# A change to a kernel

A Trainium2 kernel in raw Bass. Each change is traced through the code before it is run; then its result is given, and at the end why.

## The inputs

The reference program's inputs, by name, type and shape:

~~~text
x: float32 [32, 128, 256]
ctx_1024: float32 [32, 128, 256]
g_xattn: float32 [1]
g_ffn: float32 [1]
L0_xattn_wq_w: float32 [256, 256]
L0_xattn_wq_b: float32 [256]
L0_xattn_wk_w: float32 [256, 256]
L0_xattn_wk_b: float32 [256]
L0_xattn_wv_w: float32 [256, 256]
L0_xattn_wv_b: float32 [256]
L0_xattn_dense_w: float32 [256, 256]
L0_xattn_dense_b: float32 [256]
L0_ffn_router_w: float32 [256, 14]
L0_ffn_w1: float32 [14, 256, 512]
L0_ffn_b1: float32 [14, 512]
L0_ffn_w2: float32 [14, 512, 256]
L0_ffn_b2: float32 [14, 256]
~~~

## The kernel

This version passes the check below. Parts that the changes do not touch are left out, as marked.

~~~python
from contextlib import ExitStack
import numpy as np
import concourse.bass as bass
from concourse import mybir
P = 128
B = 32
D = 256
DC = D // P
H = 16
DH = D // H
HQ = 4
QUADS = H // HQ
# ... lines 13 to 16 left out
E = 14
F = 512
FC = F // P
TOK = B * P
# ... lines 21 to 26 stand in the diff
EPS = 1e-5
NO_TOKEN = TOK
# ... lines 29 to 34 stand in the diff
UPW = B2_AT + D
F32 = mybir.dt.float32
BF16 = mybir.dt.bfloat16
F16 = mybir.dt.float16
I32 = mybir.dt.int32
ALU = mybir.AluOpType
ACT = mybir.ActivationFunctionType
AX_X = mybir.AxisListType.X
CONST_COLS = {}
def build_constants():
# ... lines 45 to 47 left out
    blocks = {
        "ident": (p == j),
        "later": np.where((np.arange(RT)[None, :] > p % RT) | (p % RT == RT - 1), NEG, 0.0),
        "rows_of": np.concatenate(
            [np.where(p % RT < RT - 1, j == RT * g + p % RT, j < RT * g) for g in range(P // RT)], axis=1),
# ... lines 53 to 58 stand in the diff
    at = 0
    for name, block in blocks.items():
        CONST_COLS[name] = (at, at + block.shape[1])
        at += block.shape[1]
    return np.concatenate([np.asarray(b, dtype=np.float32) for b in blocks.values()], axis=1)
# ... lines 64 to 67 left out
        self.slot = k % 4
        self.par = k % 2
        self.round = i + k // 4
        self.static = isinstance(i, int)
    def ok(self, last=B - 1):
        return not self.static or 0 <= self.n <= last
    def back(self, k):
        return Batch(self.i, self.k - k)
def wait(eng, sem, value):
    if isinstance(value, int) and value <= 0:
        return
    eng.wait_ge(sem, value)
def run_steps(eng, step, deepest=9):
    first = -(-deepest // 4)
# ... lines 82 to 88 left out
def flamingo_kernel(nc, x, ctxt, gates, wq, wk, wv, wd, bqk, bv, bd, rw, w1b, w2, consts, out):
    token_rows = nc.dram_tensor("token_rows", [TOK + P, ROW], F32, kind="Internal").ap()
    token_names = nc.dram_tensor("token_names", [NAMES, 2], I32, kind="Internal").ap()
    x_view = x.rearrange("b s d -> s b d")
    out_rows = out.rearrange("b s d -> (b s) d")
    with ExitStack() as ctx:
        def sb(name, shape, dt=F32):
            return ctx.enter_context(nc.sbuf_tensor(name, shape, dt))
        def sem(name):
            return ctx.enter_context(nc.semaphore(name))
        w_ring = sb("w_ring", [P, R, UPW])
        W2 = sb("W2", [P, E, FC, D])
        C = sb("C", [P, consts.shape[1]])
        def const(name):
            a, b = CONST_COLS[name]
            return C[:, a:b]
        ident = const("ident")
# ... lines 106 to 108 left out
        ones_bf = sb("ones_bf", [P, P], BF16)
        rows = sb("rows", [P, 4, ROW])
# ... lines 111 to 114 left out
        onehot = sb("onehot", [P, 2, E], BF16)
        pair_seen = sb("pair_seen", [P, E], BF16)
        seen = sb("seen", [P, E], BF16)
# ... lines 118 to 132 left out
        stats2 = sb("stats2", [P, 4, 6])
        moments2 = sb("moments2", [P, 4, 2])
# ... lines 135 to 140 left out
        taken = [0]
        def part(n):
            taken[0] += n
            assert taken[0] <= ARENA, taken
            return arena[:, taken[0] - n:taken[0]]
# ... lines 146 to 163 left out
        probs_t = part(QUADS * HQ * P).rearrange("p (q v s) -> p q v s", q=QUADS, v=HQ)
        rinv_rep = part(D)
        rinv_t = part(D)
# ... lines 167 to 194 stand in the diff
        v_w_loaded = sem("v_w_loaded")
        out_w_loaded = sem("out_w_loaded")
        experts_loaded = sem("experts_loaded")
# ... lines 198 to 238 left out
        x2_ready = sem("x2_ready")
        stats2_done = sem("stats2_done")
        moments2_ready = sem("moments2_ready")
# ... lines 242 to 248 left out
        seen_ready = sem("seen_ready")
        pos_ready = sem("pos_ready")
        row_stored = [sem(f"row_stored{r}") for r in range(4)]
# ... lines 252 to 255 left out
        vector_waits = sem("vector_waits")
        counts_done = sem("counts_done")
        table_step = sem("table_step")
        slot_columns = sem("slot_columns")
        slot_lines = sem("slot_lines")
        scalar_waits = sem("scalar_waits")
        tables_ready = sem("tables_ready")
        rows_fetched = [sem(f"rows_fetched{r}") for r in range(R)]
        fetch_named = sem("fetch_named")
        gx_transposed = sem("gx_transposed")
        gx_ready = sem("gx_ready")
        hid_done = sem("hid_done")
        hid_t_ready = sem("hid_t_ready")
        base_ready = sem("base_ready")
        up_loaded = [sem(f"up_loaded{r}") for r in range(R)]
        y_done = sem("y_done")
        out_ready = sem("out_ready")
        idx_ready = sem("idx_ready")
        out_stored = [sem(f"out_stored{r}") for r in range(R)]
        block = ctx.enter_context(nc.Block())
        @block.sync
        def _(sp):
            def hold(sem_, value):
                wait(sp, sem_, value)
                if not isinstance(value, int):
                    sp.sem_inc(load_waits, 1)
            def load(b):
# ... lines 283 to 287 left out
                sp.dma_start(c_in[:, b.slot, :, :].rearrange("p c s -> p (c s)"),
                             ctxt[:, bass.ds(b.n, 1), :].rearrange("p b n -> p (b n)")
                             ).then_inc(c_loaded[b.slot], 16)
# ... lines 291 to 296 stand in the diff
                if t.static and t.n == 0:
                    sp.dma_start(C[:, :], consts).then_inc(consts_loaded, 16)
                    for dst, src, loaded in ((wk_sb, wk, qk_w_loaded), (wq_sb, wq, qk_w_loaded), (wv_sb, wv, v_w_loaded),
                                             (wd_sb, wd, out_w_loaded), (rw_sb, rw, out_w_loaded)):
                        sp.dma_start(dst, src).then_inc(loaded, 16)
                b = t.back(7)
                if b.ok():
                    store(b)
# ... lines 305 to 321 stand in the diff
        @block.gpsimd
        def _(pool):
            done = [0]
            def link(ins):
                done[0] += 1
                ins.then_inc(setup_pool, 1)
                pool.wait_ge(setup_pool, done[0])
# ... lines 329 to 340 left out
            def hold(sem_, value):
                wait(pool, sem_, value)
                if not isinstance(value, int):
                    pool.sem_inc(pool_waits, 1)
# ... lines 345 to 348 left out
            def scatter_name(b):
                pool.indirect_dma_start(
                    out=token_names, out_offset=bass.IndirectOffsetOnAxis(ap=pos[:, b.slot:b.slot + 1], axis=0),
                    in_=name[:, b.slot, :], in_offset=None).then_inc(name_stored[b.slot], 16)
            def mask_keys(n):
                hold(k_ready, n.n + 1)
                hold(scores_ready, n.n - 1)
                for ch in range(DC):
                    ins = pool.tensor_tensor(
                        k_masked[:, n.par, ch, :, :],
                        k_t[:, ch, :].rearrange("p (o s) -> p o s", o=1).to_broadcast([P, HT, P]),
# ... lines 360 to 365 stand in the diff
                    hold(rinv_ready, c.n + 1)
                    hold(mixed_done, t.n - 4)
# ... lines 368 to 379 left out
                first = a2.static and a2.n == 0
# ... lines 381 to 387 left out
                if a2.ok():
                    hold(x_loaded[a2.slot], (a2.round + 1) * 16)
                    hold(x2_ready, a2.n - 3)
                    pool.tensor_tensor(x_biased[:, a2.slot, :], x_in[:, a2.slot, :], resid_bias,
                                       ALU.add).then_inc(x_used, 1)
                if g.ok() and g.par == 1:
                    for b in (g.back(1), g):
                        hold(name_stored[b.slot], b.round * 16 + 16)
                        pool.tensor_copy(name[:, b.slot, 0:1],
                                         const("token")[:, bass.ds(b.n, 1)]).then_inc(token_written, 1)
                    hold(token_written, g.n + 1)
                    hold(pos_ready, g.n + 1)
                    hold(weight_ready, g.n + 1)
                    scatter_name(g.back(1))
                if a2.ok() and not first:
# ... lines 403 to 434 stand in the diff
                pool.wait_ge(out_stored[k], 16 * (SLOTS // R))
        @block.scalar
        def _(act):
            act.dma_start(gate_raw[:, :], gates.to_broadcast([P, 2])).then_inc(small_loaded, 16)
            act.dma_start(bqk_sb, bqk).then_inc(small_loaded, 16)
            act.dma_start(bv_sb, bv).then_inc(small_loaded, 16)
# ... lines 441 to 446 stand in the diff
                    act.wait_ge(max_ready, b.n * 4 + (q + 1))
                    wait(act, probs_transposed, b.n * 4 + (q - 3))
                    for v in range(HQ):
                        h = q * HQ + v
                        ins = act.activation(probs[:, q, v, :], bank[q][:, v * P:(v + 1) * P], ACT.Exp,
                                             bias=negmax[:, b.par, h:h + 1], accum_out=rsum[:, b.par, h:h + 1])
                    ins.then_inc(probs_ready, 1)
                def transposed_probs(n, q):
                    act.wait_ge(probs_transposed, n.n * 4 + (q + 1))
                    wait(act, av_done, n.n)
                    act.activation(probs_t[:, q, :, :].rearrange("p v s -> p (v s)"),
                                   bank[4 + q % 2][:, :], ACT.Copy).then_inc(probs_t_scalar, 1)
# ... lines 459 to 480 left out
                if a.ok():
                    act.wait_ge(v_done, a.n + 1)
                    wait(act, av_done, a.n - 3)
# ... lines 484 to 488 left out
                if b.ok():
                    transposed_probs(b, 2)
# ... lines 491 to 523 stand in the diff
        def _(dve):
            def cast_constants():
# ... lines 526 to 529 left out
                dve.tensor_copy(before_bf[:, :], const("before")).then_inc(consts_cast, 1)
# ... lines 531 to 533 left out
            def fold_gate():
                dve.wait_ge(out_bias_done, 1)
                dve.tensor_tensor(resid_bias, bank[7][:, 0:D], bd_rep, ALU.add).then_inc(bv_spread, 1)
                dve.wait_ge(bv_spread, 2)
# ... lines 538 to 543 stand in the diff
                    dve.wait_ge(scores_ready, b.n + 1)
                    dve.tensor_reduce(negmax[:, b.par, q * HQ:(q + 1) * HQ],
                                      bank[q][:, :].rearrange("p (v k) -> p v k", v=HQ),
                                      axis=AX_X, op=ALU.max, negate=True).then_inc(max_ready, 1)
                def transposed_probs(q):
                    dve.wait_ge(probs_transposed, b.n * 4 + (q + 1))
                    wait(dve, av_done, b.n)
                    dve.tensor_copy(probs_t[:, q, :, :].rearrange("p v s -> p (v s)"),
                                    bank[4 + q % 2][:, :]).then_inc(probs_t_vector, 1)
                def normed(n, dst, src, mom, rs, ready, signal):
# ... lines 554 to 559 stand in the diff
                if h.static and h.n == B - 1:
                    normed(h, rows[:, h.slot, 0:D], rows[:, h.slot, D:2 * D], moments2, rstd2, rstd2_ready, h_ready)
# ... lines 562 to 570 left out
                if c.ok():
                    dve.wait_ge(rinv_t_ready, c.n + 1)
# ... lines 573 to 584 stand in the diff
                        dve.wait_ge(onehot_ready, f.n + 1)
                        ins = dve.tensor_tensor(rank_at[:, :, :],
                                                bank[5][:, RANK:RANK + 2 * E].rearrange("p (r e) -> p r e", r=2),
# ... lines 588 to 591 left out
                    else:
                        dve.sem_inc(mixed_ready, 1)
# ... lines 594 to 597 left out
                if a2.ok():
                    dve.wait_ge(qk_done, a2.n + 1)
                    wait(dve, scores_ready, a2.n - 1)
# ... lines 601 to 608 left out
                if c.ok():
                    dve.wait_ge(dense_done, c.n + 1)
                    dve.wait_ge(x_used, c.n + 1)
# ... lines 612 to 617 stand in the diff
                    wait(dve, rinv_rep_ready, b.n)
                    dve.reciprocal(rinv[:, :], rsum[:, b.par, :]).then_inc(rinv_ready, 1)
                if f.ok() and f.par == 1:
                    base = (f.n - 1) * 4
                    dve.wait_ge(exp_logits_ready, f.n + 1)
                    dve.tensor_reduce(exp_sum[:, :], exp_logits[:, :, :], axis=AX_X,
                                      op=ALU.add).then_inc(route_step, 1)
                    dve.tensor_tensor(pair_seen[:, :], onehot[:, 0, :], onehot[:, 1, :],
                                      ALU.add).then_inc(route_step, 1)
                    dve.wait_ge(mixed_ready, t.n - 3)
                    dve.tensor_tensor(rank_at[:, :, :], rank_at[:, :, :], onehot[:, :, :],
                                      ALU.mult).then_inc(route_step, 1)
# ... lines 630 to 644 left out
                if e.ok() and e.par == 1:
                    pair = logits[:, e.slot - 1:e.slot + 1, :]
                    base = (e.n - 1) * 4
                    dve.wait_ge(mixed_ready, t.n - 3)
                    dve.tensor_reduce(route_max[:, :], pair, axis=AX_X, op=ALU.max).then_inc(route_step, 1)
                    dve.wait_ge(route_step, base + 1)
                    top = route_max[:, :].rearrange("p (r o) -> p r o", o=1).to_broadcast([P, 2, E])
                    dve.tensor_tensor(route_eq[:, :, :], pair, top, ALU.is_equal).then_inc(route_step, 1)
                    dve.tensor_tensor(shifted[:, :, :], pair, top, ALU.subtract).then_inc(shifted_ready, 2)
                    dve.wait_ge(route_step, base + 2)
                    dve.tensor_tensor(route_order[:, :, :], route_eq[:, :, :],
                                      const("first").rearrange("p (o e) -> p o e", o=1).to_broadcast([P, 2, E]),
                                      ALU.mult).then_inc(route_step, 1)
                    dve.wait_ge(route_step, base + 3)
                    dve.tensor_reduce(route_pick[:, :], route_order[:, :, :], axis=AX_X,
                                      op=ALU.max).then_inc(route_step, 1)
                    dve.wait_ge(route_step, base + 4)
# ... lines 662 to 674 stand in the diff
                if a.ok():
# ... lines 676 to 726 stand in the diff
                    slot(k, i * R + k, i)
            for k in range(R):
# ... lines 729 to 734 stand in the diff
                    for half_ in range(DC):
                        at = (k * DC + half_) * P
# ... lines 737 to 788 left out
                if f.ok() and f.par == 1:
                    pe.wait_ge(onehot_ready, f.n + 1)
                    wait(pe, seen_ready, f.n - 1)
                    if not b.ok():
                        pe.wait_ge(mixed_ready, t.n - 4)
                    at = bank[5][:, RANK:RANK + 2 * E]
                    pe.matmul(at, before_bf[:, :], onehot[:, :, :].rearrange("p r e -> p (r e)"),
                              start=True, stop=False)
                    pe.matmul(at[:, E:2 * E], ones_bf[:, :], onehot[:, 0, :], start=False, stop=False)
# ... lines 798 to 803 stand in the diff
                        ins = pe.transpose(bank[5][:, ch * P:(ch + 1) * P], rinv_rep[:, ch * P:(ch + 1) * P], ident)
                if c.ok() or e.ok() or (f.ok() and f.par == 1):
                    ins.then_inc(mixed_done, 1)
                if c.ok():
# ... lines 808 to 813 stand in the diff
                    pe.wait_ge(xh_ready, t.n - 1)
# ... lines 815 to 820 left out
                if c.ok():
# ... lines 822 to 824 left out
                    for ch in range(DC):
# ... lines 826 to 831 stand in the diff
                if a.ok():
                    if a.static and a.n == 0:
# ... lines 834 to 841 left out
                if a1.ok() or h.ok():
# ... lines 843 to 851 left out
                    if h.ok():
# ... lines 853 to 855 left out
                        for ch in range(DC):
# ... lines 857 to 915 stand in the diff
                slot(k, SLOTS - R + k, SLOTS // R - 1, left=R - k)
# ... lines 917 to 956 left out
~~~

## The check

Each version is built for the chip and then run in the instruction-level simulator with its race detector on. The run must end, and the outputs must be finite and agree with the reference within bounds. A version can fail by a data race, a semaphore race, a deadlock, NaN or inf, wrong values, a read of memory that it has not written, or a refusal by the build. The simulator fills memory that was never written with NaN and refuses most reads of bytes that still belong to an earlier tile.

## Change 1, to the kernel above

~~~diff
--- before.py
+++ after.py
@@ -21,6 +21,9 @@
 REGION = TOK + P
 SLOTS = (TOK - E) // P + E
 R = 5
+RING = [0, 1, 2, 0, 1]
+EARLY = 2 * R
+EARLY_BATCHES = 24
 IDLE_ROWS = (SLOTS - TOK // P) * P
 ROW = 2 * D
 NEG = -1.0e9
@@ -29,6 +32,9 @@
 NAMES = E * REGION + IDLE_ROWS
 LOGIT = D
 RANK = LOGIT + 16
+COUNT = RANK + 32
+LINES = COUNT + 16
+ROUND = 1.5 * 2.0 ** 23
 HEAD_OF = [ch * HG + HT * q + v for q in range(QUADS) for ch in range(DC) for v in range(HT)]
 B1_AT = DC * F
 B2_AT = B1_AT + FC
@@ -53,6 +59,7 @@
         "before": (p < j),
         "headmask": (p // DH) % HT == np.arange(HT)[None, :],
         "first": np.broadcast_to(16.0 - e, (P, E)),
+        "next_region": np.broadcast_to(REGION * (e + 1), (P, E)),
         "region": np.broadcast_to(REGION * e, (P, E)),
         "token": P * np.arange(B)[None, :] + p,
     }
@@ -167,28 +174,32 @@
         attn_t = part(D)
         bd_rep = attn_t
         bv_rep = x_biased[:, 3, :].rearrange("p (c s) -> p c s", c=DC)
-        taken[0] = 0
-        g_rows = part(R * ROW).rearrange("p (r n) -> p r n", r=R)
-        g_xt = part(R * D).rearrange("p (r c s) -> p r c s", r=R, c=DC)
-        g_base = part(R * D).rearrange("p (r n) -> p r n", r=R)
-        hid_t = part(R * F).rearrange("p (r c s) -> p r c s", r=R, c=FC)
-        g_out = part(R * D).rearrange("p (r n) -> p r n", r=R)
-        g_name = part(R * 2).bitcast(I32).rearrange("p (r o) -> p r o", o=2)
-        fetch_idx = part(R).bitcast(I32)
-        slot_table = part(2 * P).bitcast(I32)
-        slot_rows = slot_table[:, 0:P]
-        slot_expert = slot_table[:, P:2 * P]
-        slot_names = part(SLOTS * 2).bitcast(I32).rearrange("p (s o) -> p s o", o=2)
-        t_tiles = part(E)
-        t_cum = part(E)
-        t_one = part(E)
-        t_past = part(E)
-        t_start = part(E)
-        t_e = part(1)
-        t_c = part(1)
-        t_row = part(1)
+        g_rows = sb("g_rows", [P, R, ROW])
+        g_xt = sb("g_xt", [P, 3, DC, P])
+        hid_t = sb("hid_t", [P, 3, FC, P])
+        g_out = sb("g_out", [P, R, D])
+        g_name = sb("g_name", [P, R, 2], I32)
+        fetch_idx = sb("fetch_idx", [P, R], I32)
+        slot_names = sb("slot_names", [P, SLOTS, 2], I32)
+        slot_table = sb("slot_table", [P, 2, SLOTS], I32)
+        slot_rows = slot_table[:, 0, :]
+        slot_expert = slot_table[:, 1, :]
+        t_tiles = sb("t_tiles", [P, E])[:, :]
+        t_cum = sb("t_cum", [P, E])[:, :]
+        t_one = sb("t_one", [P, E])[:, :]
+        t_past = sb("t_past", [P, E])[:, :]
+        t_key = sb("t_key", [P, E])[:, :]
+        t_at = sb("t_at", [P, E + 1])[:, :]
+        t_low = sb("t_low", [P, E])[:, :]
+        t_high = sb("t_high", [P, E])[:, :]
+        t_taken = sb("t_taken", [P, E + 1])[:, :]
+        t_round = sb("t_round", [P, E])[:, :]
+        t_key_base = sb("t_key_base", [P, E])[:, :]
+        t_e = sb("t_e", [P, 1])[:, :]
+        t_c = sb("t_c", [P, 1])[:, :]
+        t_row = sb("t_row", [P, 1])[:, :]
         bank = [ctx.enter_context(nc.psum_tensor(f"bank{k}", [P, 512], F32)) for k in range(8)]
-        hid_bank = [bank[k] for k in (0, 1, 2, 6, 7)]
+        hid_bank = [bank[RING[k]] for k in range(R)]
         small_loaded = sem("small_loaded")
         consts_loaded = sem("consts_loaded")
         qk_w_loaded = sem("qk_w_loaded")
@@ -291,6 +302,30 @@
             def store(b):
                 hold(h_ready, b.n + 1)
                 sp.dma_start(token_rows[bass.ds(b.n * P, P), :], rows[:, b.slot, :]).then_inc(row_stored[b.slot], 16)
+            def load_names(r, s):
+                row = sp.value_load(slot_rows[0:1, bass.ds(s, 1)], min_val=0, max_val=NAMES - P)
+                sp.dma_start(slot_names[:, bass.ds(s, 1), :].rearrange("p s o -> p (s o)"), token_names[bass.ds(row, P), :]
+                             ).then_inc(names_loaded[r], 16)
+            def load_up(r, s):
+                ex = sp.value_load(slot_expert[0:1, bass.ds(s, 1)], min_val=0, max_val=E - 1)
+                sp.dma_start(w_ring[:, r, :], w1b[bass.ds(ex, 1), :, :].rearrange("e p n -> (e p) n")
+                             ).then_inc(up_loaded[r], 16)
+            def early(t):
+                if t == 33:
+                    for r in range(4):
+                        hold(name_stored[r], 16 * (EARLY_BATCHES // 4) + 16)
+                    hold(tables_ready, 1)
+                    for k in range(R):
+                        load_names(k, k)
+                        if k < 2:
+                            load_up(k, k)
+                if t == 34:
+                    for k in range(2, R):
+                        load_up(k, k)
+                if t == 35:
+                    for k in range(R):
+                        hold(names_loaded[k], 16)
+                        load_names(k, R + k)
             def step(t):
                 if t.ok():
                     load(t)
@@ -305,17 +340,13 @@
                 if t.static and 5 <= t.n < 12:
                     for e in (2 * (t.n - 5), 2 * (t.n - 5) + 1):
                         sp.dma_start(W2[:, e, :, :].rearrange("p c n -> p (c n)"), w2[e]).then_inc(experts_loaded, 16)
+                if t.static:
+                    early(t.n)
             run_steps(sp, step)
             for r in range(4):
                 hold(name_stored[r], 16 * (B // 4) + 16)
-            hold(tables_ready, 1)
-            def load_names(r, s):
-                row = sp.value_load(slot_rows[0:1, bass.ds(s, 1)], min_val=0, max_val=NAMES - P)
-                sp.dma_start(slot_names[:, bass.ds(s, 1), :].rearrange("p s o -> p (s o)"), token_names[bass.ds(row, P), :]
-                             ).then_inc(names_loaded[r], 16)
-            for k in range(R):
-                load_names(k, k)
-            with sp.Fori(1, SLOTS // R) as i:
+            hold(tables_ready, 2)
+            with sp.Fori(EARLY // R, SLOTS // R) as i:
                 for k in range(R):
                     hold(names_loaded[k], i * 16)
                     load_names(k, i * R + k)
@@ -360,6 +391,42 @@
                         const("headmask").rearrange("p (v o) -> p v o", o=1).to_broadcast([P, HT, P]),
                         ALU.mult)
                 ins.then_inc(k_masked_ready, 1)
+            def fetch(r, s, rnd, source=token_rows):
+                hold(names_loaded[r], rnd * 16 + 16)
+                pool.tensor_copy(fetch_idx[:, r:r + 1], slot_names[:, bass.ds(s, 1), 0]).then_inc(fetch_named, 1)
+                hold(fetch_named, s + 1)
+                pool.indirect_dma_start(
+                    out=g_rows[:, r, :], out_offset=None, in_=source,
+                    in_offset=bass.IndirectOffsetOnAxis(ap=fetch_idx[:, r:r + 1], axis=0)
+                ).then_inc(rows_fetched[r], 16)
+            def store(r, s):
+                hold(idx_ready, s + 1)
+                hold(out_ready, s + 1)
+                pool.indirect_dma_start(
+                    out=out_rows, out_offset=bass.IndirectOffsetOnAxis(ap=g_name[:, r, 0:1], axis=0),
+                    in_=g_out[:, r, :], in_offset=None, bounds_check=TOK - 1, oob_is_err=False
+                ).then_inc(out_stored[r], 16)
+            early_rows = token_rows[0:EARLY_BATCHES * P, :]
+            def again(r, s, rnd, source=token_rows):
+                hold(base_ready, s + 1)
+                fetch(r, s + R, rnd + 1, source)
+                store(r, s)
+            def early(t):
+                if t == 34:
+                    for r in range(4):
+                        hold(row_stored[r], 16 * (EARLY_BATCHES // 4))
+                    for k in range(2):
+                        fetch(k, k, 0, early_rows)
+                if t == 35:
+                    for k in range(2, R):
+                        fetch(k, k, 0, early_rows)
+                if t == 37:
+                    again(0, 0, 0, early_rows)
+                if t == 38:
+                    again(1, 1, 0, early_rows)
+                if t == 40:
+                    for k in range(2, R):
+                        again(k, k, 0, early_rows)
             def step(t):
                 a1, a2, c, h, g = t.back(1), t.back(2), t.back(4), t.back(5), t.back(9)
                 if c.ok():
@@ -403,32 +470,16 @@
                     mask_keys(a2)
                 if g.ok() and g.par == 1:
                     scatter_name(g)
+                if t.static:
+                    early(t.n)
             run_steps(pool, step)
             for r in range(4):
                 hold(row_stored[r], 16 * (B // 4))
-            hold(tables_ready, 1)
-            def fetch(r, s, rnd):
-                hold(names_loaded[r], rnd * 16 + 16)
-                pool.tensor_copy(fetch_idx[:, r:r + 1], slot_names[:, bass.ds(s, 1), 0]).then_inc(fetch_named, 1)
-                hold(fetch_named, s + 1)
-                pool.indirect_dma_start(
-                    out=g_rows[:, r, :], out_offset=None, in_=token_rows,
-                    in_offset=bass.IndirectOffsetOnAxis(ap=fetch_idx[:, r:r + 1], axis=0)
-                ).then_inc(rows_fetched[r], 16)
-            def store(r, s):
-                hold(idx_ready, s + 1)
-                hold(out_ready, s + 1)
-                pool.indirect_dma_start(
-                    out=out_rows, out_offset=bass.IndirectOffsetOnAxis(ap=g_name[:, r, 0:1], axis=0),
-                    in_=g_out[:, r, :], in_offset=None, bounds_check=TOK - 1, oob_is_err=False
-                ).then_inc(out_stored[r], 16)
             for k in range(R):
-                fetch(k, k, 0)
-            with pool.Fori(0, SLOTS // R - 1) as i:
+                again(k, R + k, 1)
+            with pool.Fori(2, SLOTS // R - 1) as i:
                 for k in range(R):
-                    hold(base_ready, i * R + (k + 1))
-                    fetch(k, i * R + (k + R), i + 1)
-                    store(k, i * R + k)
+                    again(k, i * R + k, i)
             for k in range(R):
                 store(k, SLOTS - R + k)
             for k in range(R):
@@ -441,6 +492,26 @@
             act.dma_start(bd_rep, bd.to_broadcast([P, D])).then_inc(small_loaded, 16)
             act.wait_ge(small_loaded, 64)
             act.activation(gate[:, :], gate_raw[:, :], ACT.Tanh).then_inc(tanh_done, 1)
+            def hold(sem_, value):
+                wait(act, sem_, value)
+                if not isinstance(value, int):
+                    act.sem_inc(scalar_waits, 1)
+            def load_up(r, s):
+                ex = act.value_load(slot_expert[0:1, bass.ds(s, 1)], min_val=0, max_val=E - 1)
+                act.dma_start(w_ring[:, r, :], w1b[bass.ds(ex, 1), :, :].rearrange("e p n -> (e p) n")
+                              ).then_inc(up_loaded[r], 16)
+            def gelu(k, s, rnd):
+                act.wait_ge(up_loaded[k], rnd * 16 + 16)
+                act.wait_ge(hid_done, s + 1)
+                for ch in range(FC):
+                    ins = act.activation(hid_t[:, RING[k], ch, :], hid_bank[k][:, ch * P:(ch + 1) * P], ACT.Gelu,
+                                         bias=w_ring[:, k, B1_AT + ch:B1_AT + ch + 1])
+                ins.then_inc(hid_t_ready, 1)
+            def expert_in(k, s, rnd):
+                gelu(k, s, rnd)
+                hold(hid_t_ready, s + 1)
+                hold(base_ready, s + 1)
+                load_up(k, s + R)
             def step(t):
                 a, b, c, d, e = t.back(2), t.back(3), t.back(4), t.back(6), t.back(7)
                 def exponentials(q):
@@ -491,33 +562,18 @@
                 if e.ok() and e.par == 1:
                     act.wait_ge(shifted_ready, e.n + 1)
                     act.activation(exp_logits[:, :, :], shifted[:, :, :], ACT.Exp).then_inc(exp_logits_ready, 2)
+                if t.static and t.n == 36:
+                    expert_in(0, 0, 0)
+                if t.static and t.n == 37:
+                    expert_in(1, 1, 0)
             run_steps(act, step)
-            def hold(sem_, value):
-                wait(act, sem_, value)
-                if not isinstance(value, int):
-                    act.sem_inc(scalar_waits, 1)
-            def load_up(r, s):
-                ex = act.value_load(slot_expert[0:1, bass.ds(s, 1)], min_val=0, max_val=E - 1)
-                act.dma_start(w_ring[:, r, :], w1b[bass.ds(ex, 1), :, :].rearrange("e p n -> (e p) n")
-                              ).then_inc(up_loaded[r], 16)
-            def gelu(k, s, rnd):
-                act.wait_ge(up_loaded[k], rnd * 16 + 16)
-                act.wait_ge(hid_done, s + 1)
-                for ch in range(FC):
-                    ins = act.activation(hid_t[:, k, ch, :], hid_bank[k][:, ch * P:(ch + 1) * P], ACT.Gelu,
-                                         bias=w_ring[:, k, B1_AT + ch:B1_AT + ch + 1])
-                ins.then_inc(hid_t_ready, 1)
-            act.wait_ge(tables_ready, 1)
-            load_up(0, 0)
-            act.wait_ge(rows_fetched[0], 16)
-            for k in range(1, R):
-                load_up(k, k)
-            with act.Fori(0, SLOTS // R - 1) as i:
+            expert_in(2, 2, 0)
+            expert_in(3, 3, 0)
+            expert_in(4, 4, 0)
+            act.wait_ge(tables_ready, 2)
+            with act.Fori(1, SLOTS // R - 1) as i:
                 for k in range(R):
-                    gelu(k, i * R + k, i)
-                    hold(hid_t_ready, i * R + (k + 1))
-                    hold(base_ready, i * R + (k + 1))
-                    load_up(k, i * R + (k + R))
+                    expert_in(k, i * R + k, i)
             for k in range(R):
                 gelu(k, SLOTS - R + k, SLOTS // R - 1)
         @block.vector
@@ -538,6 +594,64 @@
                 dve.wait_ge(tanh_done, 1)
                 dve.tensor_scalar(resid_bias, resid_bias, gate[:, 0:1], None, ALU.mult).then_inc(resid_bias_ready, 1)
                 dve.tensor_scalar(wd_sb, wd_sb, gate[:, 0:1], None, ALU.mult).then_inc(wd_scaled, 1)
+            done = [0]
+            def link(ins):
+                done[0] += 1
+                ins.then_inc(table_step, 1)
+                dve.wait_ge(table_step, done[0])
+            index = const("token")[:, 0:1]
+            def place(key_base):
+                link(dve.tensor_tensor_scan(t_cum, t_one, t_tiles, 0.0, ALU.mult, ALU.add))
+                link(dve.scalar_tensor_tensor(t_key, t_cum, float(-P), key_base, ALU.mult, ALU.add))
+                link(dve.tensor_scalar(t_past, t_cum, index, None, ALU.is_le))
+                link(dve.tensor_tensor(t_at[:, 1:E + 1], t_key, t_past, ALU.mult))
+                dve.tensor_reduce(t_e, t_past, axis=AX_X, op=ALU.add)
+                link(dve.tensor_reduce(t_c, t_at, axis=AX_X, op=ALU.max))
+                link(dve.tensor_scalar(t_row, index, float(P), t_c, ALU.mult, ALU.add))
+                dve.tensor_scalar(t_e, t_e, float(E - 1), None, ALU.min).then_inc(slot_columns, 1)
+            def full_tiles():
+                link(dve.tensor_scalar(t_tiles, t_tiles, ROUND, -ROUND, ALU.add, ALU.add))
+                place(const("next_region"))
+            def take_early():
+                dve.tensor_scalar(t_high, t_cum, float(EARLY), None, ALU.min)
+                link(dve.tensor_tensor(t_low, t_cum, t_tiles, ALU.subtract))
+                link(dve.tensor_scalar(t_low, t_low, float(EARLY), None, ALU.min))
+                link(dve.tensor_tensor(t_taken[:, 0:E], t_high, t_low, ALU.subtract))
+                dve.tensor_scalar(t_round, t_taken[:, 0:E], ROUND, None, ALU.add)
+                dve.tensor_scalar(t_at[:, 0:1], t_taken[:, 0:1], float(P), None, ALU.mult)
+                dve.scalar_tensor_tensor(t_key_base, t_taken[:, 1:E + 1], float(P), const("next_region"), ALU.mult, ALU.add)
+            def remaining_tiles():
+                dve.wait_ge(counts_done, 1)
+                link(dve.tensor_scalar(t_tiles, bank[7][:, 0:E], (P - 1) / 2.0, 1.0 / P, ALU.add, ALU.mult))
+                link(dve.scalar_tensor_tensor(t_tiles, t_tiles, ROUND, t_round, ALU.add, ALU.subtract))
+                place(t_key_base)
+            def table_lines(first, n):
+                if first:
+                    dve.wait_ge(slot_lines, 1)
+                dve.tensor_copy(slot_table[0:1, :, first:first + n],
+                                bank[5][0:1, LINES:LINES + 2 * n].rearrange("p (k s) -> p k s", k=2)
+                                ).then_inc(tables_ready, 1)
+            def up(r, s):
+                dve.wait_ge(gx_transposed, s + 1)
+                dve.tensor_copy(g_xt[:, RING[r], :, :].rearrange("p c s -> p (c s)"), bank[3][:, 0:D]).then_inc(gx_ready, 1)
+            def start_out(r, s, rnd):
+                wait(dve, out_stored[r], rnd * 16)
+                dve.tensor_copy(g_name[:, r, :], slot_names[:, bass.ds(s, 1), :].rearrange("p s o -> p (s o)")
+                                ).then_inc(idx_ready, 1)
+                dve.wait_ge(up_loaded[r], rnd * 16 + 16)
+                dve.wait_ge(idx_ready, s + 1)
+                dve.scalar_tensor_tensor(g_out[:, r, :], w_ring[:, r, B2_AT:B2_AT + D], g_name[:, r, 1:2].bitcast(F32),
+                                         g_rows[:, r, D:2 * D], ALU.mult, ALU.add).then_inc(base_ready, 1)
+            def result(r, s):
+                dve.wait_ge(base_ready, s + 1)
+                dve.wait_ge(y_done, s + 1)
+                dve.scalar_tensor_tensor(g_out[:, r, :], bank[4][:, 0:D], g_name[:, r, 1:2].bitcast(F32),
+                                         g_out[:, r, :], ALU.mult, ALU.add).then_inc(out_ready, 1)
+            def slot(k, s, rnd, ahead=True):
+                start_out(k, s, rnd)
+                if ahead:
+                    up((k + 2) % R, s + 2)
+                result(k, s)
             def step(t):
                 a, a1, a2, b, c, h, e, f = t, t.back(1), t.back(2), t.back(3), t.back(4), t.back(5), t.back(7), t.back(8)
                 def maxima(q):
@@ -554,6 +668,12 @@
                     dve.wait_ge(ready, n.n + 1)
                     dve.tensor_scalar(dst, src, mom[:, n.slot, 0:1], rs[:, n.slot, 1:2],
                                       ALU.subtract, ALU.mult).then_inc(signal, 1)
+                def row_moments():
+                    dve.wait_ge(x2_ready, c.n + 1)
+                    dve.bn_stats(stats2[:, c.slot, :], rows[:, c.slot, D:2 * D]).then_inc(stats2_done, 1)
+                    dve.wait_ge(stats2_done, c.n + 1)
+                    dve.sem_inc(vector_waits, 1)
+                    dve.bn_aggr(moments2[:, c.slot, :], stats2[:, c.slot, :]).then_inc(moments2_ready, 1)
                 if b.ok():
                     maxima(0)
                 last = c.static and c.n == B - 1
@@ -573,12 +693,20 @@
                     dve.wait_ge(av_done, c.n + 1)
                     wait(dve, dense_done, c.n)
                     dve.tensor_tensor(attn_t, bank[7][:, 0:D], rinv_t, ALU.mult).then_inc(attn_ready, 1)
+                if t.static and t.n == 35:
+                    up(0, 0)
+                if t.static and t.n == 36:
+                    start_out(0, 0, 0)
                 if a1.ok():
                     wait(dve, xh_transposed, a1.n - 1)
                     normed(a1, xn[:, a1.par, :], x_in[:, a1.slot, :], moments, rstd, rstd_ready, xn_ready)
                     if a1.static and a1.n == 0:
                         cast_constants()
                 if mixed:
+                    if t.static and t.n == 32:
+                        dve.tensor_scalar(t_tiles, bank[5][:, COUNT:COUNT + E], (1 - P) / 2.0, 1.0 / P, ALU.add, ALU.mult)
+                    if t.static and t.n == 33:
+                        table_lines(0, EARLY)
                     if e.ok():
                         ins = dve.tensor_copy(logits[:, e.slot, :], bank[5][:, LOGIT:LOGIT + E])
                     if f.ok() and f.par == 1:
@@ -612,6 +740,10 @@
                     wait(dve, row_stored[c.slot], c.round * 16)
                     dve.tensor_tensor(rows[:, c.slot, D:2 * D], bank[7][:, D:2 * D], x_biased[:, c.slot, :],
                                       ALU.add).then_inc(x2_ready, 1)
+                if c.ok() and last:
+                    row_moments()
+                if t.static and t.n == 35:
+                    up(1, 1)
                 if b.ok():
                     transposed_probs(1)
                     dve.wait_ge(probs_ready, b.n * 4 + 4)
@@ -662,13 +794,13 @@
                     dve.tensor_tensor(onehot[:, :, :], route_order[:, :, :],
                                       route_pick[:, :].rearrange("p (r o) -> p r o", o=1).to_broadcast([P, 2, E]),
                                       ALU.is_equal).then_inc(onehot_ready, 2)
-                if c.ok():
+                if c.ok() and not last:
                     dve.wait_ge(x2_ready, c.n + 1)
                     dve.bn_stats(stats2[:, c.slot, :], rows[:, c.slot, D:2 * D]).then_inc(stats2_done, 1)
                 if a.ok():
                     dve.wait_ge(x_loaded[a.slot], (a.round + 1) * 16)
                     dve.bn_stats(stats[:, a.slot, :], x_in[:, a.slot, :]).then_inc(stats_done, 1)
-                if c.ok():
+                if c.ok() and not last:
                     dve.wait_ge(stats2_done, c.n + 1)
                     dve.sem_inc(vector_waits, 1)
                     dve.bn_aggr(moments2[:, c.slot, :], stats2[:, c.slot, :]).then_inc(moments2_ready, 1)
@@ -676,51 +808,32 @@
                     dve.wait_ge(stats_done, a.n + 1)
                     dve.sem_inc(vector_waits, 1)
                     dve.bn_aggr(moments[:, a.slot, :], stats[:, a.slot, :]).then_inc(moments_ready, 1)
+                if t.static:
+                    early(t.n)
+            def early(t):
+                if t == 32:
+                    full_tiles()
+                if t == 33:
+                    take_early()
+                if t == 36:
+                    up(2, 2)
+                    result(0, 0)
+                if t == 37:
+                    start_out(1, 1, 0)
+                if t == 38:
+                    up(3, 3)
+                    start_out(2, 2, 0)
+                    result(1, 1)
+                if t == 39:
+                    remaining_tiles()
+                    up(4, 4)
+                    result(2, 2)
+                    table_lines(EARLY, SLOTS - EARLY)
+            dve.memset(t_one, 1.0)
+            dve.memset(t_at, 0.0)
+            dve.memset(t_taken, 0.0)
             run_steps(dve, step)
-            done = [0]
-            def link(ins):
-                done[0] += 1
-                ins.then_inc(table_step, 1)
-                dve.wait_ge(table_step, done[0])
-            index = const("token")[:, 0:1]
-            dve.memset(t_one, 1.0)
-            dve.wait_ge(counts_done, 1)
-            link(dve.tensor_scalar(t_tiles, bank[7][:, 0:E], (P - 1) / 2.0, 1.0 / P, ALU.add, ALU.mult))
-            link(dve.tensor_scalar(t_tiles, t_tiles, 2.0 ** 23, -(2.0 ** 23), ALU.add, ALU.add))
-            link(dve.tensor_tensor_scan(t_cum, t_one, t_tiles, 0.0, ALU.mult, ALU.add))
-            link(dve.tensor_scalar(t_past, t_cum, index, None, ALU.is_le))
-            dve.tensor_reduce(t_e, t_past, axis=AX_X, op=ALU.add)
-            link(dve.tensor_tensor(t_start, t_cum, t_past, ALU.mult))
-            link(dve.tensor_reduce(t_c, t_start, axis=AX_X, op=ALU.max))
-            link(dve.tensor_scalar(t_c, t_c, index, float(-P), ALU.subtract, ALU.mult))
-            link(dve.tensor_scalar(t_row, t_e, float(REGION), t_c, ALU.mult, ALU.add))
-            dve.tensor_scalar(t_e, t_e, float(E - 1), None, ALU.min).then_inc(slot_columns, 1)
-            dve.wait_ge(slot_lines, 1)
-            dve.tensor_copy(slot_table[0:1, :], bank[3][0:1, 0:2 * P]).then_inc(tables_ready, 1)
-            def up(r, s):
-                dve.wait_ge(gx_transposed, s + 1)
-                dve.tensor_copy(g_xt[:, r, :, :].rearrange("p c s -> p (c s)"), bank[3][:, 0:D]).then_inc(gx_ready, 1)
-            def base(r, s, rnd):
-                wait(dve, out_stored[r], rnd * 16)
-                dve.tensor_copy(g_name[:, r, :], slot_names[:, bass.ds(s, 1), :].rearrange("p s o -> p (s o)")
-                                ).then_inc(idx_ready, 1)
-                dve.wait_ge(up_loaded[r], rnd * 16 + 16)
-                dve.wait_ge(idx_ready, s + 1)
-                dve.scalar_tensor_tensor(g_base[:, r, :], w_ring[:, r, B2_AT:B2_AT + D], g_name[:, r, 1:2].bitcast(F32),
-                                         g_rows[:, r, D:2 * D], ALU.mult, ALU.add).then_inc(base_ready, 1)
-            def result(r, s):
-                dve.wait_ge(base_ready, s + 1)
-                dve.wait_ge(y_done, s + 1)
-                dve.scalar_tensor_tensor(g_out[:, r, :], bank[5][:, 0:D], g_name[:, r, 1:2].bitcast(F32),
-                                         g_base[:, r, :], ALU.mult, ALU.add).then_inc(out_ready, 1)
-            def slot(k, s, rnd, ahead=True):
-                base(k, s, rnd)
-                if ahead:
-                    up((k + 2) % R, s + 2)
-                result(k, s)
-            up(0, 0)
-            up(1, 1)
-            for k in range(R):
+            for k in range(3, R):
                 slot(k, k, 0)
             with dve.Fori(1, SLOTS // R - 1) as i:
                 for k in range(R):
@@ -729,6 +842,50 @@
                 slot(k, SLOTS - R + k, SLOTS // R - 1, ahead=k + 2 < R)
         @block.tensor
         def _(pe):
+            def counts(at, pair):
+                ins = pe.matmul(at, ones_bf[:, :], seen[:, :], start=True, stop=not pair)
+                if pair:
+                    for r in range(2):
+                        ins = pe.matmul(at, ones_bf[:, :], onehot[:, r, :], start=False, stop=(r == 1))
+                return ins
+            def lines(n, which):
+                pe.wait_ge(slot_columns, which)
+                pe.matmul(bank[5][0:1, LINES:LINES + n], t_row, ident[:, 0:n], start=True, stop=True)
+                return pe.matmul(bank[5][0:1, LINES + n:LINES + 2 * n], t_e, ident[:, 0:n], start=True, stop=True)
+            def up_in(r, s, rnd):
+                pe.wait_ge(rows_fetched[r], rnd * 16 + 16)
+                if not (isinstance(s, int) and s == 0):
+                    pe.wait_ge(gx_ready, s)
+                for ch in range(DC):
+                    ins = pe.transpose(bank[3][:, ch * P:(ch + 1) * P], g_rows[:, r, ch * P:(ch + 1) * P], ident)
+                ins.then_inc(gx_transposed, 1)
+            def expert(s):
+                return pe.value_load(slot_expert[0:1, bass.ds(s, 1)], min_val=0, max_val=E - 1)
+            def up(r, s, rnd):
+                pe.wait_ge(up_loaded[r], rnd * 16 + 16)
+                pe.wait_ge(gx_ready, s + 1)
+                for f in range(FC):
+                    for ch in range(DC):
+                        at = ch * F + f * P
+                        ins = pe.matmul(hid_bank[r][:, f * P:(f + 1) * P], w_ring[:, r, at:at + P], g_xt[:, RING[r], ch, :],
+                                        start=(ch == 0), stop=(ch == DC - 1))
+                ins.then_inc(hid_done, 1)
+            def down(r, s):
+                ex = expert(s)
+                pe.wait_ge(hid_t_ready, s + 1)
+                if not (isinstance(s, int) and s == 0):
+                    pe.wait_ge(out_ready, s)
+                for ch in range(FC):
+                    ins = pe.matmul(bank[4][:, 0:D], hid_t[:, RING[r], ch, :],
+                                    W2[:, bass.ds(ex, 1), ch, :].rearrange("p e n -> p (e n)"),
+                                    start=(ch == 0), stop=(ch == FC - 1))
+                ins.then_inc(y_done, 1)
+            def slot(k, s, rnd, left=R):
+                if left > 2:
+                    up_in((k + 2) % R, s + 2, rnd + (k + 2) // R)
+                if left > 1:
+                    up((k + 1) % R, s + 1, rnd + (k + 1) // R)
+                down(k, s)
             def step(t):
                 a1, a, b, c, h, e, f = (t.back(k) for k in (1, 2, 3, 4, 5, 7, 8))
                 def queries_keys(k, w):
@@ -798,6 +955,11 @@
                     for r in range(2):
                         ins = pe.matmul(at[:, r * E:(r + 1) * E], ones_bf[:, :], seen[:, :],
                                         start=False, stop=(r == 1))
+                if t.static and t.n == 32:
+                    pe.wait_ge(seen_ready, EARLY_BATCHES)
+                    ins = counts(bank[5][:, COUNT:COUNT + E], pair=False)
+                if t.static and t.n == 33:
+                    ins = lines(EARLY, 1)
                 if c.ok():
                     pe.wait_ge(rinv_rep_ready, c.n + 1)
                     for ch in range(DC):
@@ -808,6 +970,8 @@
                     pe.wait_ge(probs_t_vector, c.n * 2 + 2)
                     wait(pe, x2_ready, c.n)
                     attend()
+                if t.static and t.n == 35:
+                    up_in(0, 0, 0)
                 if a.ok():
                     if a.static and a.n == 0:
                         pe.wait_ge(qk_w_loaded, 16 * 2)
@@ -826,6 +990,20 @@
                         ins = pe.matmul(bank[7][:, D:2 * D], attn_t[:, ch * P:(ch + 1) * P], wd_sb[:, ch, :],
                                         start=(ch == 0), stop=(ch == DC - 1))
                     ins.then_inc(dense_done, 1)
+                if t.static and t.n == 35:
+                    up(0, 0, 0)
+                    up_in(1, 1, 0)
+                if t.static and t.n == 36:
+                    up(1, 1, 0)
+                    up_in(2, 2, 0)
+                if t.static and t.n == 38:
+                    up(2, 2, 0)
+                    up_in(3, 3, 0)
+                    down(1, 1)
+                if t.static and t.n == 39:
+                    counts(bank[7][:, 0:E], pair=True).then_inc(counts_done, 1)
+                    up(3, 3, 0)
+                    up_in(4, 4, 0)
                 if b.ok():
                     wait(pe, mixed_ready, t.n - 3)
                     transpose_probs(1)
@@ -857,59 +1035,23 @@
                             ins = pe.transpose(bank[6][:, (DC + ch) * P:(DC + ch + 1) * P],
                                                rows[:, h.slot, ch * P:(ch + 1) * P], ident)
                     ins.then_inc(xh_transposed, 1)
+                if t.static and t.n == 36:
+                    pe.wait_ge(experts_loaded, 16 * E)
+                    down(0, 0)
                 if b.ok():
                     pe.wait_ge(probs_t_vector, b.n * 2 + 2)
                     transpose_probs(3)
             run_steps(pe, step)
-            pe.matmul(bank[7][:, 0:E], ones_bf[:, :], seen[:, :], start=True, stop=False)
-            for r in range(2):
-                ins = pe.matmul(bank[7][:, 0:E], ones_bf[:, :], onehot[:, r, :], start=False, stop=(r == 1))
-            ins.then_inc(counts_done, 1)
-            pe.wait_ge(slot_columns, 1)
-            pe.matmul(bank[3][0:1, 0:P], t_row, ident, start=True, stop=True)
-            pe.matmul(bank[3][0:1, P:2 * P], t_e, ident, start=True, stop=True).then_inc(slot_lines, 1)
-            pe.wait_ge(tables_ready, 1)
-            pe.wait_ge(experts_loaded, 16 * E)
-            def up_in(r, s, rnd):
-                pe.wait_ge(rows_fetched[r], rnd * 16 + 16)
-                if not (isinstance(s, int) and s == 0):
-                    pe.wait_ge(gx_ready, s)
-                for ch in range(DC):
-                    ins = pe.transpose(bank[3][:, ch * P:(ch + 1) * P], g_rows[:, r, ch * P:(ch + 1) * P], ident)
-                ins.then_inc(gx_transposed, 1)
-            def expert(s):
-                return pe.value_load(slot_expert[0:1, bass.ds(s, 1)], min_val=0, max_val=E - 1)
-            def up(r, s, rnd):
-                pe.wait_ge(up_loaded[r], rnd * 16 + 16)
-                pe.wait_ge(gx_ready, s + 1)
-                for f in range(FC):
-                    for ch in range(DC):
-                        at = ch * F + f * P
-                        ins = pe.matmul(hid_bank[r][:, f * P:(f + 1) * P], w_ring[:, r, at:at + P], g_xt[:, r, ch, :],
-                                        start=(ch == 0), stop=(ch == DC - 1))
-                ins.then_inc(hid_done, 1)
-            def down(r, s):
-                ex = expert(s)
-                pe.wait_ge(hid_t_ready, s + 1)
-                if not (isinstance(s, int) and s == 0):
-                    pe.wait_ge(out_ready, s)
-                for ch in range(FC):
-                    ins = pe.matmul(bank[5][:, 0:D], hid_t[:, r, ch, :],
-                                    W2[:, bass.ds(ex, 1), ch, :].rearrange("p e n -> p (e n)"),
-                                    start=(ch == 0), stop=(ch == FC - 1))
-                ins.then_inc(y_done, 1)
-            def slot(k, s, rnd, left=R):
-                if left > 2:
-                    up_in((k + 2) % R, s + 2, rnd + (k + 2) // R)
-                if left > 1:
-                    up((k + 1) % R, s + 1, rnd + (k + 1) // R)
-                down(k, s)
-            up_in(0, 0, 0)
-            up(0, 0, 0)
-            up_in(1, 1, 0)
+            down(2, 2)
+            lines(SLOTS - EARLY, 2).then_inc(slot_lines, 1)
+            for k in range(3, R):
+                slot(k, k, 0)
             for k in range(R):
-                slot(k, k, 0)
-            with pe.Fori(1, SLOTS // R - 1) as i:
+                slot(k, R + k, 1, left=R - k)
+            up_in(0, EARLY, 2)
+            up(0, EARLY, 2)
+            up_in(1, EARLY + 1, 2)
+            with pe.Fori(2, SLOTS // R - 1) as i:
                 for k in range(R):
                     slot(k, i * R + k, i)
             for k in range(R):
~~~

### Trace

1. The diff, in order.
- Constants: `RING`, `EARLY = 10`, `EARLY_BATCHES = 24`, `COUNT`, `LINES`, `ROUND`, and block "next_region".
- Buffers: the expert tiles leave the arena; g_xt and hid_t shrink to 3 slots, g_base goes, and hid_bank becomes banks 0, 1, 2, 0, 1.
- Sync: early name and weight loads at t=33..35; the loop starts at 2.
- Pool: early fetches at t=34, 35 and `again` at 37, 38, 40; the loop starts at 2.
- Scalar: `expert_in` at t=36, 37, then three more, then a loop from 1.
- Vector: table arithmetic at t=32, 33, 39, expert work from t=35, a loop from 1.
- Tensor: counts, lines and expert work from t=32; slots 3, 4, then 5..9 with `left=R - k`, then a prologue for slot 10 and a loop from 2.

2. Constants. TOK = 4096, SLOTS = 31 + 14 = 45, SLOTS // R = 9. RANK = 272, RANK + 28 = 300; COUNT = 304 to 318; LINES = 320, second use to 320 + 70 = 390, below 512. 24 batches hold 3072 tokens; 14 experts leave at most 14*127 = 1778 in partial tiles, so at least 1294 tokens, hence at least 11 full tiles. EARLY = 10 is covered.

3. Rounding. Full tiles are (count - 63.5)/128 rounded: count 128m gives m - 0.496, count 128m+127 gives m + 0.496, both m. Count 0 gives 0. The arithmetic closes.

4. Could the names or rows be read early? Sync at t=33 holds name_stored at 16*6+16 = 112, all batches below 24. Pool holds each name_stored before the next scatter in that slot, so no later batch can make up the count. Row_stored is held at 96, and Vector waits `row_stored[c.slot], c.round * 16` before rewriting a row. Scatters of batches 24 and up land past the full tiles being read. The passing kernel already issues unordered scatter pairs into token_names.

5. Bank 5 at t=32 and 33. PE waits seen_ready 24, writes COUNT, and the later rinv transpose carries mixed_done. Vector reads COUNT ahead of its mixed_ready increment, and PE holds `wait(pe, mixed_ready, t.n - 3)` before transpose_probs(1) overwrites the bank. The lines at t=33 follow slot_columns 1 from t=32. Closed for both steps.

6. PE lost `pe.wait_ge(tables_ready, 1)`; who orders the value_load in down(0, 0)? up_in(0,0,0) at t=35 waited rows_fetched[0], which follows names_loaded, which follows Sync's tables_ready hold. For slot 10 the same chain passes through tables_ready 2. No gap there.

7. Ring reuse. Bank 0 serves slots 0, 3, 5. up(3) at t=39 follows down(0), which waited hid_t_ready 1. up(5) follows down(3), which waited hid_t_ready 4. hid_t[0] is rewritten by gelu(5) only after hid_done 6, and the Trainium skill's TensorE page says matmuls complete in program order, so down(3) has ended. g_xt[0] for slot 5 is written after gx_transposed 6, behind up(3). Reuse at distance two is ordered.

8. First trips. Vector start_out(0) at t=36 gives base_ready 1; Scalar expert_in(0) gives hid_t_ready 1; PE down(0) gives y_done 1; Vector result(0) gives out_ready 1; Pool again(0) at t=37 meets base_ready 1 and out_ready 1. At t=39 Vector waits counts_done, does up(4,4), then result(2) on y_done 3 from PE's down(2) after the steps. Then slot_lines from `lines(SLOTS - EARLY, 2)`. No cycle so far.

9. Middle trips: does each side place slot s+2 in the same order around slot s? Vector's slot is
`start_out(k, s, rnd)`, `up((k + 2) % R, s + 2)`, `result(k, s)`. Its loop `dve.Fori(1, SLOTS // R - 1)` covers slots 5..39 with ahead at its default True.
PE for slots 5..9 is `slot(k, R + k, 1, left=R - k)`, with up_in only for left > 2 and up for left > 1:
- s=5, left 5: up_in(7), up(6), down(5).
- s=6, left 4: up_in(8), up(7), down(6).
- s=7, left 3: up_in(9), up(8), down(7).
- s=8, left 2: up(9), down(8).
- s=9, left 1: down(9).
- Afterwards: up_in(0, EARLY, 2), which is slot 10, up(10), up_in(11).

10. Semaphore values there. up_in(0..9) has raised gx_transposed to 10. Vector at s=7 runs up(9), waiting for 10: met by up_in(9). result(7) raises out_ready to 8. PE down(8) waits out_ready 8: met, so y_done is 9.
Vector at s=8 (i=1, k=3) runs start_out(8), then up(0, 10): `dve.wait_ge(gx_transposed, s + 1)` needs 11. Only PE's up_in(0, 10, 2) gives it.
PE stands before that in down(4, 9): `pe.wait_ge(out_ready, s)` with s=9. out_ready 9 comes only from Vector's result(3, 8), which stands after the up(10) wait.

11. Could anything break this ring? gx_transposed is raised only in up_in and out_ready only in result. Pool, Scalar and Sync raise neither. PE's queue cannot put the slot 10 transposes ahead of a wait in its own stream. PE waits for Vector's result(8), Vector for PE's up_in(10). The cycle holds on every schedule and data.

12. Remaining places. Pool again(3) at slot 8 would hold out_ready 9 and stall behind the same point. Vector's t_tiles write at t=32 is followed by the wait on mixed_ready 29 in the e branch, ahead of full_tiles. New SBUF is about 26 KiB beyond the arena (g_rows 10240, hid_t 6144, g_out 5120, g_xt 3072 bytes, tables about 1.5 KiB); W2 is 57344 and w_ring 25680 bytes. The total cannot be formed, since ARENA is left out.

13. Weighing. The early part is ordered where printed, and no certain race or bad value comes ahead of slot 8. The cycle at PE down(9) against Vector up(10) is certain. A space refusal or an earlier race stays merely possible. The forecast is that the run stops with PE on out_ready 9 and Vector on gx_transposed 11.

Verdict before the run: it deadlocks (chance of passing: 4 in 100).

### Result

The version deadlocked.

~~~text
DeadlockException: Deadlock detected!
simulate(): machine quiescent with 6 timeline(s) still parked — deadlock:
  Core 0: DVE waits for PE, PE waits for DVE.
  The program has branches, so an instruction said to be still to come may never run.
  Core 0: DVE is stuck at I-3919 (TensorCopy, kernel.py:636): gx_transposed (Sem193) is 10 and must be >= 11. PE I-6251 (Matmult, kernel.py:860) would add 1, but comes 10 instructions after I-7034, where PE is stuck; 9 more instructions would add to it.
  Core 0: PE is stuck at I-7034 (FusedRegOps, just before kernel.py:879): out_ready (Sem204) is 8 and must be >= 9. DVE I-3866 (TensorScalarPtr, kernel.py:648) adds 1 on each pass of its loop, and DVE is stuck in that loop at I-3919; 9 more instructions would add to it.
  Core 0: PL is stuck at I-1335 (RegisterMove, just before kernel.py:405): out_ready (Sem204) is 8 and must be >= 9. DVE I-3866 (TensorScalarPtr, kernel.py:648) adds 1 on each pass of its loop, and DVE is stuck in that loop at I-3919; 9 more instructions would add to it.
  Core 0: SP is stuck at I-6851 (EventSemaphore): barrier_Pool_Activation_PE_DVE_SP_release (Sem97) is 0 and must be >= 1. PL I-6854 (EventSemaphore) would add 4, but comes 98 instructions after I-1335, where PL is stuck.
  Core 0: ACT is stuck at I-2571 (EventSemaphore, just before kernel.py:500): base_ready (Sem197) is 9 and must be >= 10. DVE I-3859 (TensorScalarPtr, kernel.py:643) adds 1 on each pass of its loop, and DVE is stuck in that loop at I-3919; 9 more instructions would add to it.
~~~

## Trying a fix

Steps 9 to 11 found it: PE parks in down(4, 9) at out_ready 8 of 9, DVE in up(0, 10) at gx_transposed 10 of 11. PE's slots 8 and 9 must place slots 10 and 11 themselves, as Vector's do, and the late prologue must go.

~~~diff
--- before.py
+++ after.py
@@ -1048,8 +1048,5 @@
                 slot(k, k, 0)
             for k in range(R):
-                slot(k, R + k, 1, left=R - k)
-            up_in(0, EARLY, 2)
-            up(0, EARLY, 2)
-            up_in(1, EARLY + 1, 2)
+                slot(k, R + k, 1)
             with pe.Fori(2, SLOTS // R - 1) as i:
                 for k in range(R):
~~~

Slot 8 on PE becomes up_in(0, 10, 2), up(4, 9, 1), down(3, 8), so gx_transposed reaches 11 before Vector needs it. rows_fetched[0] 48 comes from again(0, 5, 1), which waits only for base_ready 6. Slot 9 then runs up(0, 10, 2) after down(3, 8) has met hid_t_ready 9, so bank 0 is free. A wrong value or a race in the slots never reached is the remaining risk; the printed counts to slot 44 agree. Chance of passing: 86 in 100.

The patched version passed the check.

The pass confirms that with slots 8 and 9 at full look-ahead the ring closes and slots 10 to 44 agree; it was not run on a chip. The patch cures the fault and gives up only PE's `left=R - k` cut and its prologue. "must place" is too strong: dropping Vector's look-ahead at slots 8 and 9 and placing up(0, 10) and up(1, 11) after result(4, 9) would also match PE's order. "waits only for base_ready 6" is false: `fetch` also holds names_loaded[0] at 48 and fetch_named at 11.

## Why change 1 failed

The deciding rule comes from the code and the message: where each of two in-order engines waits for an increment that stands behind the other's wait, neither can go on. Before the change PE ran `slot(k, k, 0)` and then a loop from 1, both at full look-ahead, as Vector did, so the orders matched. A chip would hang too, since the Trainium skill's hang guide names unsatisfiable semaphore waits as a cause; not run.

The trace in hindsight. The forecast before the run was right. Steps 9 and 10 decided it by listing both orders around slot 8 and counting the two semaphores. Step 12's remark on Pool holding out_ready 9 is confirmed as well. Step 5 leans partly on left-out lines for the mixed_ready increment, and step 12 leaves the space total open because ARENA is not printed. The result settles that the build accepts the kernel and that nothing was reported before slot 8. The patched version carries the same early work and passes the check, which settles the doubts about it in the simulator only.

To carry over. When a software-pipelined loop is peeled or its look-ahead is cut on one engine, list the per-slot order of look-ahead and result on every partner engine at the seam, and compare each wait with the increments issued before it.
